# A change to a kernel

A Trainium2 kernel in raw Bass. Each change is traced through the code before it is run; then its result is given, and at the end why.

## The inputs

The reference program's inputs, by name, type and shape:

~~~text
L0_attn_x: float32 [2, 2048, 128]
L0_attn_Wq: float32 [128, 128]
L0_attn_Wk: float32 [128, 128]
L0_attn_Wv: float32 [128, 128]
L0_attn_Wo: float32 [128, 128]
L0_attn_delta: float32 [128]
L0_attn_G1: float32 [128, 64]
L0_attn_G2: float32 [64, 128]
L0_attn_norm_w: float32 [128]
L0_ffn_wqkv: float32 [2, 128, 1536]
L0_ffn_q_scale: float32 [2, 64]
L0_ffn_k_scale: float32 [2, 64]
L0_ffn_wo: float32 [2, 512, 128]
L0_ffn_ln_g: float32 [2, 128]
L0_ffn_ln_b: float32 [2, 128]
L0_ffn_w1: float32 [2, 128, 682]
L0_ffn_b1: float32 [2, 682]
L0_ffn_w2: float32 [2, 341, 128]
L0_ffn_b2: float32 [2, 128]
L0_c: float32 [2, 128]
L0_wmod: float32 [128, 768]
L1_attn_W_A: float32 [16, 128]
L1_attn_W_V: float32 [128, 128]
L1_attn_W_O: float32 [128, 128]
L1_attn_b_O: float32 [128]
L1_ffn_gate_w: float32 [16, 128]
L1_ffn_expert_w: float32 [16, 128, 128]
L1_ffn_expert_b: float32 [16, 128]
L1_c: float32 [2, 128]
L1_wmod: float32 [128, 768]
~~~

## The kernel

This version passes the check below. Parts that the changes do not touch are left out, as marked.

~~~python
from contextlib import ExitStack
import concourse.bass as bass
import numpy as np
from concourse import mybir
F32 = mybir.dt.float32
BF16 = mybir.dt.bfloat16
U32 = mybir.dt.uint32
ALU = mybir.AluOpType
ACT = mybir.ActivationFunctionType
AX_X = mybir.AxisListType.X
P = 128
B, T, E = 2, 2048, 128
NT = T // P
TILES = B * NT
# ... lines 15 to 33 left out
        self.sem, self.names, self.n = sem, names, 0
# ... lines 35 to 39 left out
    def at(self, name, i):
        if isinstance(i, int):
            i = min(i, TILES - 1)
        return (i + self.base + PRIMED) * len(self.names) + self.names.index(name) + 1
# ... lines 44 to 46 left out
def pipeline(eng, stages, n=TILES):
    lag = max(k for _, k in stages)
    start = -(-lag // RING) * RING
    for s in range(start):
        for f, k in stages:
            if 0 <= s - k:
                f(s - k, (s - k) % RING)
    with eng.Fori(0, (n - start) // RING) as j:
        for u in range(RING):
            for f, k in stages:
                f(j * RING + (start + u - k), (start + u - k) % RING)
    for s in range(n, n + lag):
        for f, k in stages:
            if s - k < n:
                f(s - k, (s - k) % RING)
# ... lines 62 to 70 left out
        self.psum = ctx.enter_context(nc.psum_tensor("psum", [P, 8, BANK], F32))
        self.bank = [self.psum[:, k, :] for k in range(8)]
# ... lines 73 to 189 left out
def normalize(c, st, rows, i):
    c.nc.vector.tensor_scalar(rows, c.x[:, i, :], c.mean[:, bass.ds(i, 1)], c.rstd[:, bass.ds(i, 1)],
                              ALU.subtract, ALU.mult).then_inc(st("norm"), 1)
# ... lines 193 to 197 left out
def linear_attention(c):
# ... lines 199 to 202 left out
    with ExitStack() as ctx:
# ... lines 204 to 213 left out
        state = sb("la_state", [P, P])
# ... lines 215 to 228 left out
        eg, lg, sgate = ring("eg", E), ring("lg", E), ring("sgate", E)
# ... lines 230 to 233 left out
        v_norm, g_norm = st("v_norm", "norm"), st("g_norm", "scaled", "shifted")
# ... lines 235 to 242 left out
        a_dec = st("a_dec", "start", "end", "base", "inv", "levels")
        v_qk = st("v_qk", "qe", "ke")
        g_qk = st("g_qk", "qs", "kend")
        p_att = st("p_att", "l0123", "l4", "kendT", "gate")
        v_att = st("v_att", *[f"m{k}" for k in range(NLEV)], "clip")
        a_kend = st("a_kend", "kendT", "eg")
        a_gate = st("a_gate", "ln", "sg")
        p_out = st("p_out", "o", "state")
# ... lines 251 to 257 left out
        every = [v_norm, g_norm, p_h, a_h, p_proj, a_proj, v_clip, a_sig, v_kq, g_dist, v_abs, a_dec, v_qk, g_qk, p_att,
                 v_att, a_kend, a_gate, p_out, v_state, a_sq, v_ms, g_rr, v_on, p_oT, a_oT, p_wo, v_x]
        LOADS = 10
        with nc.Block() as block:
# ... lines 262 to 270 left out
            def _(gp):
                prime(gp, every)
                nc.gpsimd.memset(attn[...], 0.0)
                nc.gpsimd.memset(ones[:, :], 1.0)
                nc.gpsimd.memset(state[:, :], 0.0)
            @block.vector
            def _(dve):
                dve.wait_ge(loaded, 16 * LOADS)
                nc.vector.tensor_scalar(delta[:, 0:1], delta[:, 1:2], -1.0, None, ALU.mult).then_inc(pre, 1)
                nc.vector.tensor_scalar(wo[:, :], wo[:, :], norm_w[:, 0:1], None, ALU.mult).then_inc(pre, 1)
                dve.wait_ge(pre, 2)
                nc.vector.tensor_tensor(wog[:, :, :], rows_bc(wo[:, :], B), c.mod[:, 0, :, GA, :],
                                        ALU.mult).then_inc(pre, 1)
                dve.wait_ge(pre, 3)
        with nc.Block() as block:
            @block.vector
            def _(dve):
                def norm(i, u):
                    dve.wait_ge(p_h.sem, p_h.at("hT", i - RING))
                    normalize(c, v_norm, rows[:, u, :], i)
                def clip(i, u):
                    dve.wait_ge(a_proj.sem, a_proj.at("exz", i))
                    nc.vector.tensor_scalar_min(ex[:, u, 0, :], ex[:, u, 0, :], MAX_EXP).then_inc(v_clip("exz"), 1)
                    dve.wait_ge(a_proj.sem, a_proj.at("exy", i))
                    nc.vector.tensor_scalar_min(ex[:, u, 1, :], ex[:, u, 1, :], MAX_SIG).then_inc(v_clip("exy"), 1)
                def keys(i, u):
                    dve.wait_ge(a_sig.sem, a_sig.at("ln", i))
                    nc.vector.tensor_tensor_scan(cum[:, u, :], ones[:, :], ln[:, u, 0, :], 0.0, ALU.mult, ALU.add)\
                      .then_inc(v_kq("cum"), 1)
                    dve.wait_ge(v_kq.sem, v_kq.at("cum", i))
                    nc.vector.tensor_scalar(last[:, u, :], cum[:, u, P - 1:P], -1.0, None, ALU.mult)\
                      .then_inc(v_kq("last"), 1)
                    dve.wait_ge(a_sig.sem, a_sig.at("sg", i))
                    nc.vector.tensor_tensor(kq[:, u, 0, :], ex[:, u, 0, :], sg[:, u, 0, :], ALU.mult)\
                      .then_inc(v_kq("k"), 1)
                    nc.vector.tensor_tensor(kq[:, u, 1, :], y[:, u, :], sg[:, u, 1, :], ALU.mult)\
                      .then_inc(v_kq("q"), 1)
                def absolute(i, u):
                    dve.wait_ge(g_dist.sem, g_dist.at(f"d{NLEV - 1}", i))
                    d = dist[:, u, 1:, :]
                    nc.vector.scalar_tensor_tensor(out=d, in0=d, scalar=-1.0, in1=d, op0=ALU.mult, op1=ALU.min)\
                      .then_inc(v_abs("abs"), 1)
                def scaled(i, u):
                    dve.wait_ge(a_dec.sem, a_dec.at("levels", i))
                    nc.vector.tensor_tensor(qe[:, u, :, :], dec[:, u, 0:NLEV, :], rows_bc(kq[:, u, 1, :], NLEV),
                                            ALU.mult).then_inc(v_qk("qe"), 1)
                    nc.vector.tensor_tensor(ke[:, u, :, :], dec[:, u, 1:NLEV + 1, :],
                                            rows_bc(kq[:, u, 0, :], NLEV), ALU.mult).then_inc(v_qk("ke"), 1)
                def levels(i, u):
                    for k in range(NLEV):
                        dve.wait_ge(p_att.sem, p_att.at(level_step[k], i))
                        if k:
                            dve.wait_ge(v_att.sem, v_att.at(f"m{k - 1}", i))
                        dve.nop(nofuse=True)
                        nc.vector.copy_predicated(attn[:, u, :, :], rows_bc(masks[:, k, :], GH), level[k])\
                          .then_inc(v_att(f"m{k}"), 1)
                    dve.wait_ge(a_kend.sem, a_kend.at("eg", i))
                    nc.vector.tensor_scalar_min(eg[:, u, :], eg[:, u, :], MAX_SIG).then_inc(v_att("clip"), 1)
                def update(i, u):
                    dve.wait_ge(p_out.sem, p_out.at("state", i))
                    for h in range(GH):
                        s = slice(GD * h, GD * h + GD)
                        nc.vector.scalar_tensor_tensor(
                            out=state[s, s], in0=state[s, s], scalar=dstart[s, u, P - 1:P],
                            in1=out[s, E + GD * h:E + GD * h + GD], op0=ALU.mult, op1=ALU.add)\
                          .then_inc(v_state(f"s{h}"), 1)
                    dve.wait_ge(a_gate.sem, a_gate.at("sg", i))
                    nc.vector.tensor_tensor(og[:, u, :], out[:, 0:E], sgate[:, u, :], ALU.mult)\
                      .then_inc(v_state("og"), 1)
                def mean_square(i, u):
                    dve.wait_ge(a_sq.sem, a_sq.at("sq", i))
                    nc.vector.tensor_reduce(ms[:, u, :], osq[:, u, :].rearrange("p (h d) -> p h d", h=GH), AX_X,
                                            ALU.add).then_inc(v_ms("sum"), 1)
                    dve.wait_ge(v_ms.sem, v_ms.at("sum", i))
                    nc.vector.tensor_scalar(ms[:, u, :], ms[:, u, :], 1.0 / GD, 1e-5, ALU.mult, ALU.add)\
                      .then_inc(v_ms("eps"), 1)
                def normed(i, u):
                    dve.wait_ge(g_rr.sem, g_rr.at("pow", i))
                    o3 = og[:, u, :].rearrange("p (h d) -> p h d", h=GH)
                    nc.vector.tensor_tensor(o3, o3, cols_bc(rr[:, u, :], GD), ALU.mult).then_inc(v_on("on"), 1)
                def residual(i, u):
# ... lines 352 to 358 stand in the diff
                def distances(i, u):
                    gp.wait_ge(v_kq.sem, v_kq.at("cum", i))
                    for k, h in enumerate(HALVES):
                        blocks = cum[:, u, :].rearrange("p (n w) -> p n w", w=2 * h)
                        nc.gpsimd.tensor_tensor(dist[:, u, k, :].rearrange("p (n w) -> p n w", w=2 * h), blocks,
                                                blocks[:, :, h - 1:h].broadcast_to([P, P // (2 * h), 2 * h]),
                                                ALU.subtract).then_inc(g_dist(f"d{k}"), 1)
                def ends(i, u):
                    gp.wait_ge(v_kq.sem, v_kq.at("q", i))
                    gp.wait_ge(a_dec.sem, a_dec.at("end", i))
                    nc.gpsimd.tensor_tensor(qs[:, u, :], kq[:, u, 1, :], dstart[:, u, :], ALU.mult)\
                      .then_inc(g_qk("qs"), 1)
                    nc.gpsimd.tensor_tensor(kend[:, u, :], kq[:, u, 0, :], dend[:, u, :], ALU.mult)\
                      .then_inc(g_qk("kend"), 1)
                def inverse_rms(i, u):
                    gp.wait_ge(v_ms.sem, v_ms.at("eps", i))
                    nc.gpsimd.tensor_tensor(rr[:, u, :], ms[:, u, :], c.minus_half[:, 0:GH], ALU.pow)\
                      .then_inc(g_rr("pow"), 1)
                def shift(i, u):
                    gp.wait_ge(v_norm.sem, v_norm.at("norm", i))
                    modulate(c, nc.gpsimd, g_norm, rows[:, u, :], i, 0, SA, CA)
                pipeline(gp, [(inverse_rms, 7), (ends, 4), (distances, 3), (shift, 0)])
            @block.scalar
            def _(act):
                def kend_rows(i, u):
                    act.wait_ge(p_att.sem, p_att.at("gate", i))
                    nc.scalar.activation(kendT[:, u, :], tr[:, 0:P], ACT.Copy).then_inc(a_kend("kendT"), 1)
                    nc.scalar.activation(eg[:, u, :], tr[:, 2 * P:3 * P], ACT.Exp, scale=-1.0)\
                      .then_inc(a_kend("eg"), 1)
                def square(i, u):
                    act.wait_ge(v_state.sem, v_state.at("og", i))
                    nc.scalar.activation(osq[:, u, :], og[:, u, :], ACT.Square).then_inc(a_sq("sq"), 1)
                def o_columns(i, u):
                    act.wait_ge(p_oT.sem, p_oT.at("oT", i))
                    nc.scalar.activation(oT[:, u, :], tr[:, P:2 * P], ACT.Copy).then_inc(a_oT("oT"), 1)
                def decays(i, u):
                    act.wait_ge(v_kq.sem, v_kq.at("last", i))
                    nc.scalar.activation(dstart[:, u, :], cum[:, u, :], ACT.Exp, scale=-1.0,
                                         bias=reset[:, bass.ds(i, 1)]).then_inc(a_dec("start"), 1)
                    nc.scalar.activation(dend[:, u, :], cum[:, u, :], ACT.Exp, bias=last[:, u, :])\
                      .then_inc(a_dec("end"), 1)
                    act.wait_ge(g_dist.sem, g_dist.at("d0", i))
                    nc.scalar.activation(dec[:, u, 0, :], dist[:, u, 0, :], ACT.Exp, scale=-1.0)\
                      .then_inc(a_dec("base"), 1)
                    nc.scalar.activation(dec[:, u, NLEV, :], dist[:, u, 0, :], ACT.Exp).then_inc(a_dec("inv"), 1)
                    act.wait_ge(v_abs.sem, v_abs.at("abs", i))
                    nc.scalar.activation(dec[:, u, 1:NLEV, :], dist[:, u, 1:NLEV, :], ACT.Exp)\
# ... lines 406 to 411 stand in the diff
                      .then_inc(a_proj("exy"), 1)
                    nc.scalar.activation(y[:, u, :], proj[:, P:2 * P], ACT.Copy).then_inc(a_proj("y"), 1)
                    nc.scalar.activation(v[:, u, :], proj[:, 2 * P:3 * P], ACT.Copy).then_inc(a_proj("v"), 1)
                    nc.scalar.activation(g1T[0:GD, u, :], proj[0:GD, 3 * P:4 * P], ACT.Copy)\
                      .then_inc(a_proj("g1"), 1)
                def sigmoids(i, u):
                    act.wait_ge(v_clip.sem, v_clip.at("exy", i))
                    nc.scalar.activation(ln[:, u, :, :], ex[:, u, :, :], ACT.Ln, bias=1.0).then_inc(a_sig("ln"), 1)
                    act.wait_ge(a_sig.sem, a_sig.at("ln", i))
                    nc.scalar.activation(sg[:, u, :, :], ln[:, u, :, :], ACT.Exp, scale=-1.0).then_inc(a_sig("sg"), 1)
                def gate(i, u):
                    act.wait_ge(v_att.sem, v_att.at("clip", i))
                    nc.scalar.activation(lg[:, u, :], eg[:, u, :], ACT.Ln, bias=1.0).then_inc(a_gate("ln"), 1)
                    act.wait_ge(a_gate.sem, a_gate.at("ln", i))
                    nc.scalar.activation(sgate[:, u, :], lg[:, u, :], ACT.Exp, scale=-1.0).then_inc(a_gate("sg"), 1)
                def h_columns(i, u):
# ... lines 428 to 435 stand in the diff
                    pe.wait_ge(v_state.sem, v_state.at("og", i - 1))
                    pe.wait_ge(g_qk.sem, g_qk.at("qs", i))
                    nc.tensor.matmul(out[:, 0:E], qs[:, u, :], state[:, :], start=True, stop=True)
                    pe.wait_ge(v_att.sem, v_att.at(f"m{NLEV - 1}", i))
                    for h in range(GH):
                        m = nc.tensor.matmul(out[:, GD * h:GD * h + GD], attn[:, u, h, :],
                                             v[:, u, GD * h:GD * h + GD], start=False, stop=True,
                                             skip_group_check=True)
                    m.then_inc(p_out("o"), 1)
                    pe.wait_ge(a_kend.sem, a_kend.at("kendT", i))
                    nc.tensor.matmul(out[:, E:2 * E], kendT[:, u, :], v[:, u, :], start=True, stop=True)\
                      .then_inc(p_out("state"), 1)
                def scores(i, u):
                    pe.wait_ge(v_qk.sem, v_qk.at("ke", i))
                    for k in range(NLEV):
                        pe.wait_ge(v_att.sem, v_att.at("m3" if k < 4 else "m4", i - 1))
                        for h in range(GH):
                            s = slice(GD * h, GD * h + GD)
                            lv = (k + NLEV - 1) % NLEV
                            m = nc.tensor.matmul(level[k][:, h, :], ke[s, u, lv, :], qe[s, u, k, :],
                                                 start=True, stop=True)
                        if k >= 3:
                            m.then_inc(p_att(level_step[k]), 1)
                    pe.wait_ge(g_qk.sem, g_qk.at("kend", i))
                    pe.wait_ge(v_x.sem, v_x.at("x", i - 2))
                    nc.tensor.transpose(tr[:, 0:P], kend[:, u, :], c.ident[:, :]).then_inc(p_att("kendT"), 1)
                    nc.tensor.matmul(tr[:, 2 * P:3 * P], g1T[0:GD, u, :], g2[:, :], start=True, stop=True)\
                      .then_inc(p_att("gate"), 1)
                def o_turn(i, u):
                    pe.wait_ge(a_kend.sem, a_kend.at("eg", i + 1))
                    pe.wait_ge(v_on.sem, v_on.at("on", i))
                    nc.tensor.transpose(tr[:, P:2 * P], og[:, u, :], c.ident[:, :]).then_inc(p_oT("oT"), 1)
                def project(i, u):
                    pe.wait_ge(a_h.sem, a_h.at("hT", i))
                    pe.wait_ge(a_proj.sem, a_proj.at("g1", i - 1))
                    nc.tensor.matmul(proj[:, 0:P], wk[:, :], hT[:, u, :], start=True, stop=True)\
                      .then_inc(p_proj("z"), 1)
                    nc.tensor.matmul(proj[:, P:2 * P], wq[:, :], hT[:, u, :], start=True, stop=True)\
                      .then_inc(p_proj("y"), 1)
                    nc.tensor.matmul(proj[:, 2 * P:3 * P], hT[:, u, :], wv[:, :], start=True, stop=True)\
                      .then_inc(p_proj("v"), 1)
                    nc.tensor.matmul(proj[0:GD, 3 * P:4 * P], g1[:, :], hT[:, u, :], start=True, stop=True)\
                      .then_inc(p_proj("g1"), 1)
                def o_project(i, u):
                    pe.wait_ge(a_oT.sem, a_oT.at("oT", i))
                    nc.tensor.matmul(tr[:, 3 * P:4 * P], oT[:, u, :], wog[:, i // NT, :], start=True, stop=True)\
                      .then_inc(p_wo("wo"), 1)
                def h_turn(i, u):
                    pe.wait_ge(g_norm.sem, g_norm.at("shifted", i))
                    pe.wait_ge(a_h.sem, a_h.at("hT", i - 1))
                    nc.tensor.transpose(small[:, 0:P], rows[:, u, :], c.ident[:, :]).then_inc(p_h("hT"), 1)
                pipeline(pe, [(project, 2), (o_turn, 7), (h_turn, 1), (output, 6), (o_project, 7), (scores, 5)])
def start_layers(c, y):
    nc = c.nc
    with ExitStack() as ctx:
        v_norm = c.steps(ctx, "sl_norm", "norm", "scaled", "shifted")
        with nc.Block() as block:
            @block.gpsimd
            def _(gp):
                prime(gp, [v_norm])
            @block.vector
            def _(dve):
                dve.wait_ge(v_norm.sem, PRIMED * 3)
                with dve.Fori(0, TILES) as i:
                    normalize(c, v_norm, y[:, i, :], i)
                    dve.wait_ge(v_norm.sem, v_norm.at("norm", i))
                    modulate(c, nc.vector, v_norm, y[:, i, :], i, 0, SB, CB)
def end_layers(c, y):
    nc = c.nc
    with ExitStack() as ctx:
        done = c.sem(ctx, "el_done")
        with nc.Block() as block:
            @block.vector
            def _(dve):
                for b in range(B):
                    t = slice(b * NT, b * NT + NT)
                    nc.vector.tensor_tensor(y[:, t, :], y[:, t, :], rows_bc(c.mod[:, 0, b, GB, :], NT), ALU.mult)\
                      .then_inc(done, 1)
                    dve.wait_ge(done, 2 * b + 1)
                    nc.vector.tensor_tensor(c.x[:, t, :], c.x[:, t, :], y[:, t, :], ALU.add).then_inc(done, 1)
def windowed_attention(c, y, ctx):
    nc, inp, bk = c.nc, c.inp, c.bank
    sb = c.sb(ctx)
    wqkv = sb("wa_wqkv", [P, 3 * INNER])
    wo = sb("wa_wo", [P, INNER // P, E])
    tabs = sb("wa_tabs", [P, 4, NT, WD])
    scales = sb("wa_scales", [P, 4, WD])
    bias32 = sb("wa_bias32", [P, 2, P])
    bias = sb("wa_bias", [P, 2, P], BF16)
    identb = sb("wa_identb", [P, P], BF16)
    keep = sb("wa_keep", [P, TILES + 1])
    ring = lambda name, *shape: sb("wa_" + name, [P, RING, *shape])
    rows, hT = ring("rows", E), ring("hT", P + 1)
    ks = ring("v", INNER)
    vm = ring("vm", INNER)
    pair = lambda name, *shape: sb("wa_" + name, [P, 2, *shape])
    sq = pair("sq", 2, INNER)
    ss, rn, rq = ring("ss", 2 * WH), ring("rn", 2 * WH), ring("rq", WH)
    qr, kr = ring("qr", INNER), ring("kr", INNER)
    tmp = pair("tmp", 2, INNER)
    qT, kT = pair("qT", WH // 2, P), pair("kT", WH // 2, P)
    kbT = pair("kbT", WH // 2, P)
    mx, nb, rs, rrs = (ring(n, WH) for n in ("mx", "nb", "rs", "rrs"))
    pr = pair("p", WH, P)
    pT = pair("pT", 2, WH // 2, P)
    ob, oT = pair("o", INNER), pair("oT", INNER // P, P)
    loaded, pre = c.sem(ctx, "wa_loaded"), c.sem(ctx, "wa_pre")
    st = lambda name, *names: c.steps(ctx, "wa_" + name, *names)
# ... lines 544 to 548 left out
    v_ss = st("v_ss", "sum", "clip")
# ... lines 550 to 607 left out
    def run(l):
# ... lines 609 to 612 left out
        with nc.Block() as block:
            @block.gpsimd
            def _(gp):
# ... lines 616 to 620 left out
                def rotate(i, u):
# ... lines 622 to 625 left out
                    gp.wait_ge(v_ss.sem, v_ss.at("clip", i))
# ... lines 627 to 639 left out
                pipeline(gp, [(stage, 0), (rotate, 4)])
            @block.vector
            def _(dve):
# ... lines 643 to 653 left out
                def norms(i, u):
# ... lines 655 to 657 left out
                    nc.vector.tensor_scalar_max(ss[:, u, :], ss[:, u, :], 1e-24).then_inc(v_ss("clip"), 1)
# ... lines 659 to 687 left out
                pipeline(dve, [(scale, 5), (row_max, 6), (residual, 9), (rotate, 3), (norms, 3), (output, 7)])
            @block.scalar
            def _(act):
                def o_columns(i, u):
# ... lines 692 to 719 left out
                def h_columns(i, u):
# ... lines 721 to 737 left out
                pipeline(act, [(squares, 3), (exps(0), 6), (turned("qT", qT), 5), (exps(1), 6), (turned("kT", kT), 5), (values, 3),
                               (p_columns, 6), (o_columns, 8), (h_columns, 1)])
            @block.tensor
            def _(pe):
# ... lines 742 to 819 left out
                pipeline(pe, [(turn_q, 5), (values, 7), (turn_k, 5), (turn_p(0), 6), (turn_h, 1), (qkv, 2),
                              (turn_p(1), 6), (turn_o, 8), (scores, 5), (project, 8)])
    return prepare, load_layer, run
def gated_mlp(c, y, ctx):
# ... lines 824 to 877 left out
    def run(l):
# ... lines 879 to 881 left out
        with nc.Block() as block:
            @block.gpsimd
            def _(gp):
# ... lines 885 to 891 left out
                pipeline(gp, [(stage, 0), (inverse_std, 1)])
            @block.vector
            def _(dve):
# ... lines 895 to 917 left out
                pipeline(dve, [(statistics, 1), (residual, 3), (multiply, 2), (normalize, 1)])
            @block.scalar
            def _(act):
                def h_columns(i, u):
# ... lines 922 to 938 left out
                pipeline(act, [(hn_columns, 2), (h_columns, 0), (gelu, 2)])
            @block.tensor
            def _(pe):
# ... lines 942 to 972 left out
                pipeline(pe, [(turn_hn, 2), (turn_back, 1), (down, 3), (turn_h, 0), (up, 2)])
    return prepare, load_layer, run
def causal_convolution(c):
    nc, inp, bk = c.nc, c.inp, c.bank
    PAIRS = B * CH
    with ExitStack() as ctx:
# ... lines 979 to 996 left out
        v_norm = st("v_norm", "norm", "scaled", "shifted")
# ... lines 998 to 1033 left out
        with nc.Block() as block:
            @block.vector
            def _(dve):
                def norm(i, u):
                    dve.wait_ge(p_h.sem, p_h.at("hT", i - RING))
                    normalize(c, v_norm, rows[:, u, :], i)
                    dve.wait_ge(v_norm.sem, v_norm.at("norm", i))
                    modulate(c, nc.vector, v_norm, rows[:, u, :], i, 1, SA, CA)
                pipeline(dve, [(norm, 0)])
            @block.tensor
            def _(pe):
# ... lines 1045 to 1057 left out
                pipeline(pe, [(turn_h, 0), (project, 1)])
            @block.scalar
            def _(act):
                def h_columns(i, u):
# ... lines 1062 to 1069 left out
                pipeline(act, [(outputs, 1), (h_columns, 0)])
# ... lines 1071 to 1095 left out
        with nc.Block() as block:
            @block.sync
            def _(sp):
# ... lines 1099 to 1102 left out
                pipeline(sp, [(fetch, 0)], n=PAIRS)
                sp.nop(nofuse=True)
            @block.tensor
            def _(pe):
# ... lines 1107 to 1116 left out
                pipeline(pe, [(convolve, 0)], n=PAIRS)
            @block.vector
            def _(dve):
# ... lines 1120 to 1125 left out
                pipeline(dve, [(keep, 0)], n=PAIRS)
        with nc.Block() as block:
            @block.gpsimd
            def _(gp):
# ... lines 1130 to 1133 left out
                pipeline(gp, [(stage, 0)])
            @block.tensor
            def _(pe):
# ... lines 1137 to 1145 left out
                pipeline(pe, [(turn_o, 0), (project, 1)])
            @block.scalar
            def _(act):
                def o_columns(i, u):
                    act.wait_ge(p_oT.sem, p_oT.at("oT", i))
                    nc.scalar.activation(oT[:, u, :], bk[0][:, 0:P], ACT.Copy).then_inc(a_oT("oT"), 1)
                pipeline(act, [(o_columns, 0)])
            @block.vector
            def _(dve):
# ... lines 1155 to 1160 left out
                pipeline(dve, [(residual, 1)])
def experts(c, out_ap):
    nc, inp, bk = c.nc, c.inp, c.bank
    with ExitStack() as ctx:
# ... lines 1165 to 1182 left out
        v_norm, g_norm = st("v_norm", "norm"), st("g_norm", "scaled", "shifted")
# ... lines 1184 to 1235 left out
        with nc.Block() as block:
            @block.vector
            def _(dve):
                def norm(i, u):
# ... lines 1240 to 1289 left out
                pipeline(dve, [(relu, 4), (norm, 0), (choose, 3), (total_of, 5), (gate_max, 2)])
            @block.gpsimd
            def _(gp):
                def shift(i, u):
                    gp.wait_ge(v_norm.sem, v_norm.at("norm", i))
# ... lines 1295 to 1302 left out
                pipeline(gp, [(shift, 0), (residual, 5)])
            @block.tensor
            def _(pe):
# ... lines 1306 to 1309 left out
                def gate(i, u):
# ... lines 1311 to 1322 left out
                pipeline(pe, [(turn_h, 1), (gate, 2), (up, 3)])
            @block.scalar
            def _(act):
                def h_columns(i, u):
# ... lines 1327 to 1340 left out
                pipeline(act, [(relu, 4), (h_columns, 1), (gate_exp, 2)])
# ... lines 1342 to 1407 left out
    own, before, none = np.where(k <= q, 0.0, NEG), np.where(k >= q, 0.0, NEG), np.full((WIN, WIN), NEG)
# ... lines 1409 to 1443 left out
~~~

## The check

Each version is built for the chip and then run in the instruction-level simulator with its race detector on. The run must end, and the outputs must be finite and agree with the reference within bounds. A version can fail by a data race, a semaphore race, a deadlock, NaN or inf, wrong values, a read of memory that it has not written, or a refusal by the build. The simulator fills memory that was never written with NaN and refuses most reads of bytes that still belong to an earlier tile. The race detector takes semaphore waits and drains, with what follows from them, as order. Queue order serves between TensorE's matmuls and transposes, except in the row-tile case below; on another engine it does not order a compute instruction's write after an earlier compute instruction's read, whatever the distance. It also counts as data races, when nothing orders them, two engines on one PSUM bank and 32-partition quadrant, reads included; two matmuls from different row tiles of one tiling mode into one bank and quadrant; and two Pool instructions in which different Q7 cores both read or both write the same 16 partitions, the cores being counted from each operand's start partition. A wait on an engine's compute instruction covers its earlier compute instructions. Most reads of SBUF or PSUM bytes last written under another tensor's name are refused, padding included.

## Change 1, to the kernel above

~~~diff
--- before.py
+++ after.py
@@ -352,7 +352,7 @@
                     dve.wait_ge(p_wo.sem, p_wo.at("wo", i))
                     nc.vector.tensor_tensor(c.x[:, i, :], c.x[:, i, :], tr[:, 3 * P:4 * P], ALU.add)\
                       .then_inc(v_x("x"), 1)
-                pipeline(dve, [(levels, 6), (clip, 3), (absolute, 4), (normed, 7), (keys, 3), (norm, 0),
+                pipeline(dve, [(clip, 3), (normed, 7), (absolute, 4), (levels, 6), (keys, 3), (norm, 0),
                                (update, 6), (scaled, 4), (residual, 7), (mean_square, 6)])
             @block.gpsimd
             def _(gp):
@@ -406,6 +406,7 @@
                       .then_inc(a_dec("levels"), 1)
                 def projections(i, u):
                     act.wait_ge(p_proj.sem, p_proj.at("g1", i))
+                    act.wait_ge(p_out.sem, p_out.at("state", i - 4))
                     nc.scalar.activation(ex[:, u, 0, :], proj[:, 0:P], ACT.Exp, bias=delta[:, 0:1], scale=-1.0)\
                       .then_inc(a_proj("exz"), 1)
                     nc.scalar.activation(ex[:, u, 1, :], proj[:, P:2 * P], ACT.Exp, scale=-1.0)\
@@ -428,8 +429,8 @@
                     act.wait_ge(p_h.sem, p_h.at("hT", i))
                     nc.scalar.activation(hT[:, u, :], small[:, 0:P], ACT.Copy).then_inc(a_h("hT"), 1)
                 nc.scalar.preload_act_table_set("natural_log_exp_and_others")
-                pipeline(act, [(kend_rows, 6), (projections, 3), (sigmoids, 3), (gate, 6), (decays, 4),
-                               (o_columns, 7), (h_columns, 1), (square, 6)])
+                pipeline(act, [(sigmoids, 3), (kend_rows, 6), (decays, 4), (gate, 6), (o_columns, 7),
+                               (h_columns, 1), (projections, 2), (square, 6)])
             @block.tensor
             def _(pe):
                 def output(i, u):
~~~

### Trace

1. Hunks.
- Hunk 1: VectorE order becomes clip(3), normed(7), absolute(4), levels(6), keys(3), norm, update, scaled, residual, mean_square; lags unchanged. Touches `ex`, `og`, `dist`, `attn`, `eg`, PSUM `level[k]`.
- Hunk 2: `projections` gains a wait on `p_out.at("state", i - 4)`; touches `v` and `p_out.sem`.
- Hunk 3: ScalarE order becomes sigmoids(3), kend_rows(6), decays(4), gate(6), o_columns(7), h_columns(1), projections(2), square(6); the lag of `projections` goes from 3 to 2. Touches PSUM `proj`, `tr`, `small`.

2. Notation: Xs is engine X in step s; a stage of lag k handles tile s-k. TensorE: project(s-2), o_turn(s-7), h_turn(s-1), output(s-6), o_project(s-7), scores(s-5). Pool: inverse_rms(s-7), ends(s-4), distances(s-3), shift(s).

3. Does the new wait close a cycle? As projections(s-2) needs project(s-2) and output(s-6), both in Ps. output(s-6) needs m4(s-6) from Vs levels and kendT(s-6) from As kend_rows, which is second, ahead of projections. First trip, s=2: i-4=-4 gives (-4+base+PRIMED)*2+2; `PRIMED`, `RING`, `base` and `prime` are left out, so the value cannot be formed. `norm` already waits at i-RING. Last trip: tile 31 waits on state(27), which exists.

4. Same-step order.
- V clip(s-3) needs A(s-1) projections, already issued.
- V normed(s-7) needs Gs inverse_rms, fed by V(s-1) mean_square.
- absolute(s-4) needs G(s-1) distances.
- A sigmoids(s-3) needs Vs clip, first in its queue.
- A kend_rows(s-6) needs P(s-1) scores.
- V levels needs P(s-1) scores and As eg.
- A decays(s-4) needs V(s-1) last and Vs absolute.
- A gate needs Vs levels clip.
- P o_turn(s-7) needs eg(s-6) and Vs normed.
- o_columns, then o_project, then residual follow.
- h_turn(s-1) needs G(s-1) shift and A(s-1) h_columns.
- V update needs Ps output and As gate; square needs update; mean_square needs square.
- scaled needs As decays; P scores(s-5) needs V(s-1) scaled, Vs levels, G(s-1) ends, Vs residual(s-7).

No chain of these edges comes back to its start, so no cycle forms.

5. PSUM `proj`: project(i) waits `a_proj.at("g1", i - 1)`, and projections(i) waits `p_proj.at("g1", i)`; writes and reads alternate. Bank `tr`: kend_rows(s-6) precedes o_turn through "eg"; o_columns precedes o_project; residual precedes scores' transpose through "x". ScalarE reads (kend_rows, o_columns) precede residual through o_turn and o_project. h_columns reading `small` against projections reading `proj` is one engine. The bank mapping is left out.

6. Write after read for projections(i), now in step i+2, slot of tile i-RING. The new wait suggests RING=4; the constant is left out, and 4 is used below. Example i=10, step 12, old tile 6.
- `v`: last read by output(6) in P12. Is it ordered? The new wait on state(6) closes it.
- `g1T`: read by scores(6) in P11, earlier on TensorE than output(6), covered by the same wait.
- `ex`, `y`: read by keys(6) in V9 ("k", "q"). output(6) waits m4(6) from V12, later on VectorE. Closed.
- `ex` read by ScalarE Ln(6): the wait `a_sig.at("ln", i)` follows it on ScalarE.

7. sigmoids(i) in step i+3, now first. Example i=10, step 13.
- `ln` slot 6: read by scan(6) in V9 and by ScalarE sg(6). sigmoids(10) waits clip(10) in V13, which covers V9; V9 waited sg(6). Closed.
- `sg`: same wait covers "k" and "q" of tile 6.

8. decays(10), step 14, writes `dstart`, `dend`, `dec` over tile 6. Readers: ends(6) in G10, scaled(6) in V10, update(6) in V12. The wait on last(10) from V13 covers V12 update, which waited output(6), which waited qs(6). `dend` is read by kend(6); scores(6) waited on it, ahead of output(6). All ordered.

9. kend_rows(10), step 16: `kendT` read by output(6) in P12, `eg` read by gate Ln(6); the wait on gate(10) from P15 covers the first, the self-wait on "ln" the second. gate(10) waits V16 clip, covering og(6) of V12. h_columns: `hT` is read by project(i-4), earlier than h_turn(i) on TensorE. `oT` and `osq` close through o_turn and og.

10. VectorE moves. clip(i) rewrites `ex` after the exz and exy waits. normed(s-7) rewrites `og` after pow, downstream of square's read. absolute reads levels 1 onward, ScalarE's "base" and "inv" read level 0: disjoint; ScalarE's read of levels 1 onward waits for "abs". levels(i) writes `attn` read by output(i-4), covered by its p_att wait. The "m4" self-wait now orders normed before update's later writes. keys(10) in V13 writes `cum`, `last`, `kq` over tile 6: decays(6) in A10 precedes ln(10); distances(6) and ends(6) precede output(6), waited by V12 update.

11. No fault was found. The riskiest access is the earlier write of `v[:, u, :]`, closed by `act.wait_ge(p_out.sem, p_out.at("state", i - 4))`. The residual doubt is the unprinted `RING` and `PRIMED`. The forecast is a pass.

Verdict before the run: it passes the check (chance of passing: 82 in 100).

### Result

The version failed with a data race.

~~~text
PsumBankConflict: PSUM bank conflict (core 0): PE WRITE(psum) and the earlier Activation READ(psum) both use PSUM bank 6, partitions 0-31, and nothing orders them: the earlier instruction is Activation instruction #46 and engine PE is only synchronized with Activation instructions through #45.
Prior Instruction I-1582 : ACT Activation out=[dt.float32@la_eg_set:[[512, 128], [1, 128]]] in=[dt.float32@psum_set+3328:[[4096, 128], [1, 128]], 0, -1, 0] func=ActivationFunctionType.Exp  update:S[la_a_kend]++1
Current Instruction I-2173 :  PE Matmult wait:S[la_v_x]>=8 out=[dt.float32@psum_set+3072:[[4096, 128], [1, 128]]] in=[dt.float32@ident_set:[[128, 128], [1, 128]], dt.float32@la_kend_set+128:[[512, 128], [1, 128]]] start_tensor_calc=True stop_tensor_calc=True is_transpose=True tile_size=(128, 128) tile_position=(0, 0)  update:S[la_p_att]++1
~~~

## Trying a fix

The transpose into `tr[:, 0:P]` (offset 3072, bank 6, `kend` slot 1) meets the ScalarE read of `tr[:, 2 * P:3 * P]` (3328) into `eg` slot 0. TensorE knows ScalarE only through #45, likely `kendT`. This fits scores(1) against kend_rows(0) in step 6. There `v_x.at("x", i - 2)` names tile -1, already primed, and o_turn, which waits for "eg", starts in step 7. Before the change, project(4) in P6 waited for projections(3) in A6, queued behind kend_rows(0). The edit `(projections, 2)` moved projections(3) to A5, before that read. Output(0) waits only for "kendT". A repair must make TensorE wait for eg(i - 1) before scores writes `tr`; doing it there keeps the new lag and order.

~~~diff
--- before.py
+++ after.py
@@ -460,4 +460,5 @@
                     pe.wait_ge(g_qk.sem, g_qk.at("kend", i))
                     pe.wait_ge(v_x.sem, v_x.at("x", i - 2))
+                    pe.wait_ge(a_kend.sem, a_kend.at("eg", i - 1))
                     nc.tensor.transpose(tr[:, 0:P], kend[:, u, :], c.ident[:, :]).then_inc(p_att("kendT"), 1)
                     nc.tensor.matmul(tr[:, 2 * P:3 * P], g1T[0:GD, u, :], g2[:, :], start=True, stop=True)\
~~~

The wait covers both kend_rows reads of the previous tile. From step 7 o_turn already waits for the same count, so only step 6 gains an edge. For tile 0 priming meets it. No cycle forms: kend_rows(0) needs scores(0) from P5 and sits behind sigmoids(3), which needs clip(3), first in V6. Other slot reuses recounted with RING 4 close. The left-out bank map, and a second fault hidden behind this one, remain the risk. Chance of passing: 88 in 100.

The patched version passed the check.

The pass confirms that TensorE lacked the wait on "eg" in the prologue. The patch cures this by real order, giving up only the overlap of that read with the transpose in step 6; the change stays whole. The cause says "Output(0) waits only for "kendT"": that holds for ScalarE alone, since `output` also waits on `v_state`, `g_qk` and `v_att`. The message bears out RING 4: the partition step of `la_eg_set` is 512 elements, and one slot of `eg` is E = 128 wide. That priming meets the waits on tile -1 rests on left-out lines. It was not run on a chip.

## Why change 1 failed

The rule, from the check and the Trainium skill, "PSUM — Partial Sum Buffer", is that two engines on one bank and quadrant must be ordered, even at disjoint columns. By that page, a chip would raise a collision error and could read wrong data if the accesses overlap in time.

The trace in hindsight. Step 5 went wrong: "kend_rows(s-6) precedes o_turn through "eg"; o_columns precedes o_project; residual precedes scores' transpose through "x"." It assumed that this steady-state chain exists in every step. With lags 7 and 5, step 6 runs `scores(1)` without `o_turn`, `o_project` or `residual`, as `if 0 <= s - k` in `pipeline` shows.

Only step 3 looked at a first trip, and only for the new wait. Step 5 quoted `a_proj.at("g1", i - 1)` by its effect on `proj` alone. It did not ask which earlier ScalarE instructions that wait stopped covering once `projections` moved a step earlier.

Step 10 is also inexact: the self-waits in `levels` are on `m{k - 1}`, so they never reach the last mask copy of the tile, which step 10 calls "m4". Step 11's "No fault was found" falls with step 5. The patched version passed, so no second fault showed.

To carry over. When a stage's lag or queue position changes in a software pipeline, list the earlier instructions that waits on that stage covered in passing. Then recheck each PSUM bank and SBUF slot whose order rested on those waits, in the steady steps and above all in the prologue steps, where longer-lag stages are skipped and waits on negative tiles order nothing.
